# A change to a kernel

A Trainium2 kernel in raw Bass. Each change is traced through the code before it is run; then its result is given, and at the end why.

## The reference

~~~python
import numpy as np
import jax
import jax.numpy as jnp
def _softmax(x, axis=-1):
    return jax.nn.softmax(x, axis=axis)
def _gelu(x):
    return jax.nn.gelu(x, approximate=True)
def _silu(x):
    return jax.nn.silu(x)
def _sigmoid(x):
    return jax.nn.sigmoid(x)
def _layernorm(x, axis=-1, eps=1e-5):
    m = jnp.mean(x, axis=axis, keepdims=True)
    v = jnp.var(x, axis=axis, keepdims=True)
    return (x - m) / jnp.sqrt(v + eps)
def _scatter_add(tgt, idx, src, axis=0):
    return tgt.at[idx].add(src)
def _segment_sum(src, seg, n):
    return jax.ops.segment_sum(src, seg, n)
kernel_name = 'mk_adj_preln_d1_adj_256_60d84c'
def setup_inputs(seed: int = 0):
    np.random.seed(seed)
    _w = jnp.asarray
    def _rec_inputs():
        import jax
        import jax.numpy as jnp
        _gk = jax.random.key(seed)
        x = -0.0005207 + 1.001 * jax.random.normal(jax.random.fold_in(_gk, 1), (8192, 256), jnp.float32)
        _a = jax.random.bernoulli(jax.random.fold_in(_gk, 2), 0.00390625, (8192, 8192))
        adj = _a.astype(jnp.int32)
        return x, adj
    x, adj = _rec_inputs()
    def _L0_gnn_setup():
        import jax, jax.numpy as jnp
        import numpy as np
        NEG_INF = -9000000000000000.0
        key = jax.random.key(seed)
        k1, k2, k3, k4 = jax.random.split(key, 4)
        N, F = (8192, 256)
        node = jax.random.normal(k1, (N, F), dtype=jnp.float32)
        adj = jax.random.randint(k2, (N, N), 0, 2, dtype=jnp.int32)
        W = jax.random.normal(k3, (F, F), dtype=jnp.float32) * (1.0 / np.sqrt(F))
        a = jax.random.normal(k4, (2 * F, 1), dtype=jnp.float32) * (1.0 / np.sqrt(F))
        return {'node': node, 'adj': adj, 'W': W, 'a': a}
    _L0_gnn_all = _L0_gnn_setup()
    _L0_gnn_in = {k: v for k, v in _L0_gnn_all.items() if k in ('W', 'a', )}
    del _L0_gnn_all
    return {
        "x": x,
        "adj": adj,
        "L0_gnn_W": _L0_gnn_in["W"],
        "L0_gnn_a": _L0_gnn_in["a"],
    }
def reference(x, adj, L0_gnn_W, L0_gnn_a):
    import jax
    import jax.numpy as jnp
    def _L0_gnn_ref(node, adj, W, a):
        import jax, jax.numpy as jnp
        import numpy as np
        NEG_INF = -9000000000000000.0
        h = node @ W
        Fdim = W.shape[0]
        s1 = h @ a[:Fdim, 0]
        s2 = h @ a[Fdim:, 0]
        e = jax.nn.leaky_relu(s1[:, None] + s2[None, :], negative_slope=0.01)
        e = jnp.where(adj > 0, e, jnp.float32(NEG_INF))
        att = jax.nn.softmax(e, axis=1)
        return h + att @ node
    h = jnp.maximum(_layernorm(x, axis=-1), 0.0)
    x = x + _L0_gnn_ref(h, adj, L0_gnn_W, L0_gnn_a)
    return x
_drawn_inputs = setup_inputs
def setup_inputs(seed=0):
    import zlib
    import numpy as np
    out = dict(_drawn_inputs(seed))
    spreads = {}
    factors = {}
    for name, (base, spread) in spreads.items():
        noise = np.random.default_rng([zlib.crc32(name.encode()), seed]).standard_normal(out[name].shape)
        drawn = base * np.exp(spread * noise) if base else spread * noise
        out[name] = jnp.asarray(drawn.astype(out[name].dtype))
    for name, factor in factors.items():
        out[name] = (out[name] * factor).astype(out[name].dtype)
    return out
~~~

## The kernel

This version passes the check below. Parts that the changes do not touch are left out, as marked.

~~~python
from contextlib import ExitStack
import concourse.bass as bass
from concourse import mybir
P = 128
EPS = 1e-5
SLOPE = 0.01
TINY = 1e-30
LOWEST_SUM = 2.0 ** -70
NO_EDGE = -1e38
ALU = mybir.AluOpType
ACT = mybir.ActivationFunctionType
AX_X = mybir.AxisListType.X
F32 = mybir.dt.float32
F32R = mybir.dt.float32r
I32 = mybir.dt.int32
def gat_layer(nc: bass.Bass, x: bass.AP, adj_t: bass.AP, w: bass.AP, a: bass.AP, out: bass.AP):
    N, F = x.shape
    T = N // P
    NB, _, _, IB = adj_t.shape
    TB = IB // P
    FD = F + 2
    KF = F // P
    G = 4
    XS = 4
    NG = T // G
    NI = NG // XS
    PG = G // 2
    U = 8
    Q = T // U
    HS = 4
    LS = 2
    assert TB == 8 and G * F == IB and PG == 2 and NI >= 3 and Q >= 3
    x_t = x.rearrange("(t p) f -> p t f", p=P)
    out_t = out.rearrange("(t p) f -> p t f", p=P)
    adj_flat = adj_t.rearrange("b t p i -> p (b t) i")
    NP = T // 2
    s1_dram = nc.dram_tensor("s1_rows", [T, P], F32, kind="Internal").ap()
    r_dram = nc.dram_tensor("r_rows", [T, P], F32, kind="Internal").ap()
    with ExitStack() as ctx:
        def sb(name, shape, dt):
            return ctx.enter_context(nc.sbuf_tensor(name, shape, dt))
        def sem(name):
            return ctx.enter_context(nc.semaphore(name))
        node_hi = sb("node_hi", [P, T, FD], F32R)
        with nc.sbuf_tensor("x_sb", [P, T, F], F32) as x_sb:
            pass
        node_lo = sb("node_lo", [P, T, F], F32R)
        ring = sb("ring", [P, U, IB], I32)
        w_buf = sb("w_buf", [P, LS, IB], F32)
        p_hi = sb("p_hi", [P, HS, IB], F32R)
        p_lo = sb("p_lo", [P, LS, IB], F32R)
        r_buf = sb("r_buf", [P, 2, IB], F32)
        wx = sb("wx", [P, KF, FD], F32)
        acc = sb("acc", [P, TB, FD], F32)
        f1 = sb("f1", [P, T], F32)
        f2 = sb("f2", [P, T], F32)
        neg_f1 = sb("neg_f1", [P, T], F32)
        s_cols = sb("s_cols", [P, T, 2], F32)
        tmp = sb("tmp", [P, 2, T], F32)
        ident = sb("ident", [P, P], F32)
        s2_max = sb("s2_max", [P, 2], F32)
# ... lines 62 to 68 left out
        denom = sb("denom", [P, 2, TB], F32)
        lowest = sb("lowest", [P, TB], F32)
        too_low = sb("too_low", [P, 2], F32)
        second_pass = sb("second_pass", [P, 1], I32)
        psum = ctx.enter_context(nc.psum_tensor("psum", [P, 8, 512], F32))
        ring_f = ring[:, :, :].bitcast(F32)
        ones = node_hi[:, :, F:FD]
        xh_dram = nc.dram_tensor("x_plus_hw", [N, F], F32, kind="Internal").ap().rearrange("(t p) f -> p t f", p=P)
# ... lines 77 to 82 left out
        r_turned = r_buf[0:T, 1, 0:P]
        r_cols = tmp[:, 1, :]
        mean_diff, squares, square_diff, rs0, newton = (nrm[:, n, :] for n in range(5))
        s1, s2 = s_cols[:, :, 0], s_cols[:, :, 1]
# ... lines 87 to 107 left out
        turned = sem("turned")
        node_t_ready = sem("node_t_ready")
        h_ready = sem("h_ready")
        h_used = sem("h_used")
        s2_max_ready = sem("s2_max_ready")
        c_ready = sem("c_ready")
        arguments_ready = sem("arguments_ready")
        exps_ready = sem("exps_ready")
        factors_ready = sem("factors_ready")
        r_ready = sem("r_ready")
        row_loaded = [sem(f"row_loaded{slot}") for slot in range(2)]
        adj_loaded = [sem(f"adj_loaded{u}") for u in range(U // 2)]
        w_ready = sem("w_ready")
        t_ready = sem("t_ready")
        p_hi_ready = sem("p_hi_ready")
        p_lo_ready = sem("p_lo_ready")
        step_done = sem("step_done")
        acc_ready = sem("acc_ready")
        acc_free = sem("acc_free")
        denom_done = sem("denom_done")
        scaled = sem("scaled")
        acc_stored = sem("acc_stored")
        lowest_done = sem("lowest_done")
        too_low_ready = sem("too_low_ready")
        second_pass_ready = sem("second_pass_ready")
        rows_stored = sem("rows_stored")
# ... lines 134 to 152 left out
        def _(sp):
            def load_x(g, s):
                sp.dma_start(x_sb[:, bass.ts(g, G), :], x_t[:, bass.ts(g, G), :]).then_inc(x_loaded[s], 16)
# ... lines 156 to 165 left out
            def load_adj(u, n=0):
                sp.dma_start(ring[:, 2 * u:2 * u + 2, :],
                             adj_flat[:, bass.ts(n * (U // 2) + u, 2), :]).then_inc(adj_loaded[u], 16)
            for u in range((U - XS) // 2):
                load_adj(u)
            def store_xh(g, s):
                sp.wait_ge(h_used, 2 + (g + 1) * PG)
                sp.dma_start(out_t[:, bass.ts(g, G), :], xh[s]).then_inc(xh_stored[s], 16)
                sp.dma_start(xh_dram[:, bass.ts(g, G), :], xh[s]).then_inc(xh_stored[s], 16)
            with sp.Fori(0, NI) as i:
                for s in range(XS):
                    store_xh(i * XS + s, s)
            for u in range((U - XS) // 2, U // 2):
                for s in (2 * u - (U - XS), 2 * u + 1 - (U - XS)):
                    sp.wait_ge(xh_stored[s], 32 * NI)
                load_adj(u)
            with sp.Fori(1, NB * Q) as n:
                for u in range(U // 2):
                    sp.wait_ge(p_lo_ready, n * U + (2 * u + 2 - U))
                    load_adj(u, n)
            sp.wait_ge(second_pass_ready, 1)
            with sp.If(sp.value_load(second_pass[0:1, 0:1]) > 0):
                sp.wait_ge(acc_stored, 16 * (NB + 1))
                sp.dma_start(s1_dram.rearrange("t p -> p t"), s1, allow_slow_non_contiguous=True).then_inc(rows_stored, 16)
                sp.wait_ge(rows_stored, 16)
                with sp.Fori(0, NB) as b:
                    sp.dma_start(s1_row, s1_dram.rearrange("t p -> (t p)")[bass.ts(b, IB)].partition_broadcast(P))\
                        .then_inc(s1_row_loaded, 16)
                    sp.dma_start(xh_rows, xh_dram[:, bass.ts(b, TB), :]).then_inc(xh_rows_loaded, 16)
                    for half in range(2):
                        with sp.Fori(0, NP) as n:
                            sp.wait_ge(pair_used, (2 * b + half) * NP + n + 1)
                            sp.dma_start(ring[:, 0:2, :], adj_flat[:, bass.ts(b * NP + n, 2), :])\
                                .then_inc(pair_loaded, 16)
                    sp.wait_ge(rows_ready, b + 1)
                    sp.dma_start(out_t[:, bass.ts(b, TB), :], acc[:, :, 0:F]).then_inc(rows_stored, 16)
                sp.wait_ge(rows_stored, 16 * (NB + 1))
        @block.gpsimd
        def _(pool):
            nc.gpsimd.memset(ident[:, :], 0.0).then_inc(ident_ready, 1)
            pool.wait_ge(ident_ready, 1)
            nc.gpsimd.affine_select(out=ident[:, :], in_=ident[:, :], compare_op=ALU.not_equal, fill=1.0, base=0,
                                    pattern=[[-1, P]], channel_multiplier=1).then_inc(ident_ready, 1)
            nc.gpsimd.memset(ones.bitcast(F32), 1.0).then_inc(ones_ready, 1)
            def low_node(g, s):
                pool.wait_ge(hi_ready, g + 1)
                pool.wait_ge(h_used, 2 + (g + 1) * PG)
                nc.gpsimd.tensor_tensor(node_lo[:, bass.ts(g, G), :], node[s],
                                        node_hi[:, bass.ts(g, G), 0:F].bitcast(F32), ALU.subtract).then_inc(lo_ready, 1)
# ... lines 215 to 217 left out
            for s in range(XS - 1):
                low_node((NI - 1) * XS + s, s)
            pool.wait_ge(s2_max_ready, 1)
            nc.gpsimd.partition_all_reduce(s2_max[:, 1:2], s2_max[:, 0:1], P, bass.bass_isa.ReduceOp.max)\
                .then_inc(c_ready, 1)
            low_node(NG - 1, XS - 1)
            def load_row(b, slot):
                pool.dma_start(r_buf[:, slot, :], r_dram.rearrange("t p -> (t p)")[bass.ts(b, IB)].partition_broadcast(P))\
                    .then_inc(row_loaded[slot], 16)
            def add_out(b):
                pool.wait_ge(scaled, b + 1)
                pool.dma_start(out_t[:, bass.ts(b, TB), :], acc[:, :, 0:F], accum_op=ALU.add).then_inc(acc_stored, 16)
            pool.wait_ge(acc_free, 1)
            pool.dma_start(r_dram, r_turned).then_inc(acc_stored, 16)
            pool.wait_ge(acc_stored, 16)
            pool.wait_ge(r_ready, 2)
            load_row(1, 1)
            for s in range(XS):
                pool.wait_ge(xh_stored[s], 32 * NI)
            with pool.Fori(0, NB // 2 - 1) as i:
                for slot in range(2):
                    pool.wait_ge(w_ready, (2 * i + slot + 1) * T)
                    load_row(2 * i + slot + 2, slot)
                    add_out(2 * i + slot)
            add_out(NB - 2)
            add_out(NB - 1)
            pool.wait_ge(lowest_done, 2)
            nc.gpsimd.partition_all_reduce(too_low[:, 1:2], too_low[:, 0:1], P, bass.bass_isa.ReduceOp.max)\
                .then_inc(too_low_ready, 1)
            pool.wait_ge(acc_stored, 16 * (NB + 1))
            pool.wait_ge(second_pass_ready, 1)
            with pool.If(pool.value_load(second_pass[0:1, 0:1]) > 0):
                with pool.Fori(0, NB) as b:
                    pool.wait_ge(candidates_done, (b + 1) * (3 * T + 1))
                    nc.gpsimd.tensor_tensor(ident[:, 0:1], ident[:, 0:1], ident[:, 1:2], ALU.add)
                    nc.gpsimd.partition_all_reduce(work2, row_max, P, bass.bass_isa.ReduceOp.max)\
                        .then_inc(row_max_ready, 1)
        @block.scalar
        def _(act):
            def root(g, s):
                act.wait_ge(var_ready, g + 1)
                nc.scalar.activation(std[:, s % 2, :], var_eps[:, s % 2, :], ACT.Sqrt).then_inc(std_ready, 1)
            def nodes(g, s, free=True):
                if free:
                    act.wait_ge(lo_ready, g - (XS - 1))
                act.wait_ge(norm_ready, g + 1)
                for k in range(G):
                    nc.scalar.activation(node[s][:, k, :], x_sb[:, bass.ds(g * G + k, 1), :].rearrange("p o f -> p (o f)"), ACT.Relu, bias=shift[:, s, k:k + 1],
                                         scale=rstd[:, s, k:k + 1]).then_inc(node_ready, 1)
            def high_node(g, s):
                act.wait_ge(node_ready, (g + 1) * G)
                nc.scalar.activation(node_hi[:, bass.ts(g, G), 0:F], node[s], ACT.Copy).then_inc(hi_ready, 1)
            def copy_turned(g, pair):
                act.wait_ge(turned, g * PG + pair + 1)
                nc.scalar.activation(node_t[pair], psum[:, pair, :], ACT.Copy).then_inc(node_t_ready, 1)
            def group(g, s, ahead=3, free=True):
                copy_turned(g, 0)
                if ahead >= 1:
                    nodes(g + 1, (s + 1) % XS, free)
                copy_turned(g, 1)
                if ahead >= 1:
                    high_node(g + 1, (s + 1) % XS)
                if ahead >= 3:
                    root(g + 3, s + 3)
            root(0, 0)
            nodes(0, 0, False)
            root(1, 1)
            high_node(0, 0)
            root(2, 2)
            act.wait_ge(wx_ready, KF * 2)
            for s in range(XS):
                group(s, s, free=(s + 1 >= XS))
            with act.Fori(1, NI - 1) as i:
                for s in range(XS):
                    group(i * XS + s, s)
            for s in range(XS):
                group((NI - 1) * XS + s, s, XS - 1 - s)
            act.wait_ge(arguments_ready, 2)
            nc.scalar.activation(f1[:, :], tmp[:, 0, :], ACT.Exp).then_inc(exps_ready, 1)
            nc.scalar.activation(f2[:, :], tmp[:, 0, :], ACT.Exp, scale=SLOPE).then_inc(exps_ready, 1)
            nc.scalar.activation(r_cols, r_cols, ACT.Exp, scale=SLOPE - 1.0).then_inc(exps_ready, 1)
            act.wait_ge(factors_ready, 3)
            def weights(step, jt, k, row, free=True):
                if free:
                    act.wait_ge(t_ready, step - 1)
                nc.scalar.activation(w_buf[:, k % LS, :], r_buf[:, row, :], ACT.Relu, bias=neg_f1[:, bass.ts(jt, 1)],
                                     scale=f2[:, bass.ts(jt, 1)]).then_inc(w_ready, 1)
            def high(step, k, free=True):
                act.wait_ge(t_ready, step + 1)
                if free:
                    act.wait_ge(step_done, step - (HS - 1))
                nc.scalar.activation(p_hi[:, k % HS, :], ring_f[:, k, :], ACT.Relu).then_inc(p_hi_ready, 1)
            def take_out(b):
                for it in range(TB):
                    if it < TB - 1:
                        act.wait_ge(acc_ready, b * (TB - 1) + it + 1)
                    else:
                        act.wait_ge(step_done, (b + 1) * T)
                    if it == 0:
                        act.wait_ge(acc_stored, 16 * (b + 1))
                    nc.scalar.activation(acc[:, it, :], psum[:, it, 0:FD], ACT.Copy).then_inc(acc_free, 1)
            def block_of_rows(b, row, first=False):
                if first:
                    act.wait_ge(acc_free, TB)
                else:
                    act.wait_ge(row_loaded[row], (b + row) * 8)
                weights(b * T, 0, 0, row, not first)
                for k in range(U):
                    weights(b * T + k + 1, k + 1, k + 1, row, not first or k >= 1)
                    high(b * T + k, k, not first or k >= HS)
                    if k == 1 and not first:
                        take_out(b - 1)
                with act.Fori(1, Q - 1) as q:
                    for k in range(U):
                        weights(b * T + q * U + k + 1, q * U + k + 1, k + 1, row)
                        high(b * T + q * U + k, k)
                for k in range(U):
                    if k < U - 1:
                        weights(b * T + (T - U) + k + 1, T - U + k + 1, k + 1, row)
                    high(b * T + (T - U) + k, k)
            block_of_rows(0, 0, first=True)
            block_of_rows(1, 1)
            with act.Fori(1, NB // 2) as i:
                block_of_rows(i * 2, 0)
                block_of_rows(i * 2 + 1, 1)
            take_out(NB - 1)
            act.wait_ge(second_pass_ready, 1)
            with act.If(act.value_load(second_pass[0:1, 0:1]) > 0):
                act.wait_ge(tile_done, 1)
                nc.scalar.activation(node_sums, psum[:, 0, 0:F], ACT.Copy).then_inc(banks_taken, 1)
                with act.Fori(0, NB) as b:
                    with act.Fori(0, T) as jt:
                        act.wait_ge(logits_done, 4 * (b * T + jt) + 4)
                        nc.scalar.activation(exps, work2, ACT.Exp).then_inc(exps_done, 1)
                        act.wait_ge(weights_done, b * T + jt + 1)
                        act.wait_ge(tile_done, b * T + jt + 1)
                        nc.scalar.activation(p_hi[:, 0, :], weights2, ACT.Copy).then_inc(weights_hi_ready, 1)
                    act.wait_ge(tile_done, (b + 1) * T + 1)
                    act.wait_ge(rows_stored, 16 * (b + 1))
                    for it in range(TB):
                        nc.scalar.activation(acc[:, it, :], psum[:, it, 0:FD], ACT.Copy).then_inc(banks_taken, 1)
        @block.vector
        def _(dve):
            nc.vector.memset(s2_max[:, :], 0.0).then_inc(h_used, 2)
            nc.vector.memset(lowest[:, :], 1.0)
            def variance(g, s, loaded):
                dve.wait_ge(x_loaded[s], loaded)
                for k in range(G):
                    last = nc.vector.bn_stats(stats[:, k, :], x_sb[:, bass.ds(g * G + k, 1), :].rearrange("p o f -> p (o f)"))
                last.then_inc(stats_done, 1)
                dve.wait_ge(stats_done, g + 1)
                nc.vector.tensor_tensor(mean_diff, stats[:, :, 1], stats[:, :, 4], ALU.subtract)
                nc.vector.tensor_tensor(mean_sum[:, s % 2, :], stats[:, :, 1], stats[:, :, 4], ALU.add)
                nc.vector.tensor_tensor(squares, stats[:, :, 2], stats[:, :, 5], ALU.add).then_inc(moments_done, 1)
                dve.wait_ge(moments_done, g * 2 + 1)
                nc.vector.scalar_tensor_tensor(out=square_diff, in0=mean_diff, scalar=0.25, in1=mean_diff,
                                               op0=ALU.mult, op1=ALU.mult)
                nc.vector.tensor_scalar(squares, squares, 1.0 / F, EPS, ALU.mult, ALU.add).then_inc(moments_done, 1)
                dve.wait_ge(moments_done, g * 2 + 2)
                nc.vector.tensor_tensor(var_eps[:, s % 2, :], squares, square_diff, ALU.add).then_inc(var_ready, 1)
            def scales(g, s):
                dve.wait_ge(std_ready, g + 1)
                nc.vector.reciprocal(rs0, std[:, s % 2, :]).then_inc(newton_done, 1)
                dve.wait_ge(newton_done, g * 4 + 1)
                nc.vector.scalar_tensor_tensor(out=newton, in0=rs0, scalar=-0.5, in1=rs0, op0=ALU.mult,
                                               op1=ALU.mult).then_inc(newton_done, 1)
                dve.wait_ge(newton_done, g * 4 + 2)
                nc.vector.tensor_tensor(newton, newton, var_eps[:, s % 2, :], ALU.mult).then_inc(newton_done, 1)
                dve.wait_ge(newton_done, g * 4 + 3)
                nc.vector.scalar_tensor_tensor(out=rstd[:, s, :], in0=newton, scalar=1.5, in1=rs0, op0=ALU.add,
                                               op1=ALU.mult).then_inc(newton_done, 1)
                dve.wait_ge(newton_done, g * 4 + 4)
                nc.vector.scalar_tensor_tensor(out=shift[:, s, :], in0=mean_sum[:, s % 2, :], scalar=-0.5,
                                               in1=rstd[:, s, :], op0=ALU.mult, op1=ALU.mult)\
                    .then_inc(norm_ready, 1)
            def take_h(g, s, pair, stored=None):
                if stored is not None:
                    dve.wait_ge(xh_stored[s], stored)
                banks = slice(4 + 2 * pair, 6 + 2 * pair)
                dve.wait_ge(h_ready, g * PG + pair + 1)
                nc.vector.tensor_copy(s_cols[:, bass.ts(g * PG + pair, 2), :], psum[:, banks, F:FD])
                nc.vector.tensor_tensor(xh[s][:, 2 * pair:2 * pair + 2, :], psum[:, banks, 0:F],
                                        x_sb[:, bass.ts(g * PG + pair, 2), :], ALU.add).then_inc(h_used, 1)
            variance(0, 0, 16)
            dve.wait_ge(weights_loaded, 32)
            for k in range(KF):
                for s in range(2):
                    nc.vector.tensor_tensor_reduce(out=products[:, 2 * k + s, :], in0=wx[:, k, 0:F], in1=a_row[:, s, :], scale=1.0,
                                                   scalar=0.0, op0=ALU.mult, op1=ALU.add,
                                                   accum_out=wx[:, k, F + s:F + s + 1]).then_inc(wx_ready, 1)
            scales(0, 0)
            for s in range(1, XS):
                variance(s, s, 16)
                if s < XS - 1:
                    scales(s, s)
            def group(g, s, stored=None, loaded=None, ahead=4):
                take_h(g, s, 0, stored)
                if ahead >= 4:
                    variance(g + 4, s, loaded)
                take_h(g, s, 1)
                if ahead >= 3:
                    scales(g + 3, (s + 3) % XS)
            for s in range(XS):
# ... lines 421 to 423 left out
                    group(i * XS + s, s, 32 * i, 16 * (i + 2))
            for s in range(XS):
                group((NI - 1) * XS + s, s, 32 * (NI - 1), ahead=XS - 1 - s)
            dve.wait_ge(h_used, 2 + NG * PG)
            nc.vector.tensor_reduce(s2_max[:, 0:1], s2, AX_X, ALU.max).then_inc(s2_max_ready, 1)
            dve.wait_ge(c_ready, 1)
            nc.vector.tensor_scalar(tmp[:, 0, :], s2, s2_max[:, 1:2], None, ALU.subtract).then_inc(arguments_ready, 1)
            nc.vector.tensor_scalar(tmp[:, 1, :], s1, s2_max[:, 1:2], 0.0, ALU.add, ALU.max)\
                .then_inc(arguments_ready, 1)
            dve.wait_ge(exps_ready, 3)
            nc.vector.tensor_scalar(neg_f1[:, :], f1[:, :], -0.5, None, ALU.mult).then_inc(factors_ready, 1)
            nc.vector.tensor_scalar(f2[:, :], f2[:, :], 0.5, None, ALU.mult).then_inc(factors_ready, 1)
            nc.vector.tensor_scalar(f1[:, :], f1[:, :], 0.5, None, ALU.mult).then_inc(factors_ready, 1)
            dve.wait_ge(r_ready, 1)
            nc.vector.tensor_copy(r_turned, psum[0:T, 0, 0:P]).then_inc(acc_free, 1)
            dve.wait_ge(r_ready, 2)
            nc.vector.tensor_copy(r_buf[:, 0, :].rearrange("p (o n) -> p o n", o=2), psum[:, 4:6, :])\
                .then_inc(acc_free, TB - 1)
            dve.wait_ge(factors_ready, 3)
            def masked(step, jt, k, loaded):
                dve.wait_ge(w_ready, step + 1)
                if k % 2 == 0:
                    dve.wait_ge(adj_loaded[k // 2], loaded)
                nc.vector.scalar_tensor_tensor(out=ring_f[:, k, :], in0=w_buf[:, k % LS, :],
                                               scalar=f1[:, bass.ts(jt, 1)], in1=ring[:, k, :], op0=ALU.add,
                                               op1=ALU.min).then_inc(t_ready, 1)
            def low(step, k, free=True):
                dve.wait_ge(p_hi_ready, step + 1)
                if free:
                    dve.wait_ge(step_done, step - (LS - 1))
                nc.vector.scalar_tensor_tensor(out=p_lo[:, k % LS, :], in0=ring_f[:, k, :], scalar=0.0,
                                               in1=p_hi[:, k % HS, :].bitcast(F32), op0=ALU.max, op1=ALU.subtract)\
                    .then_inc(p_lo_ready, 1)
            def normalise(b):
                dve.wait_ge(acc_free, (b + 2) * TB)
                nc.vector.tensor_tensor(lowest[:, :], lowest[:, :], acc[:, :, F], ALU.min)
                nc.vector.tensor_scalar(denom[:, 0, :], acc[:, :, F], TINY, None, ALU.max).then_inc(denom_done, 1)
                dve.wait_ge(denom_done, 2 * b + 1)
                nc.vector.reciprocal(denom[:, 1, :], denom[:, 0, :]).then_inc(denom_done, 1)
                dve.wait_ge(denom_done, 2 * b + 2)
                for it in range(TB):
                    last = nc.vector.tensor_scalar(acc[:, it, 0:F], acc[:, it, 0:F], denom[:, 1, it:it + 1], None,
                                                   ALU.mult)
                last.then_inc(scaled, 1)
            def block_of_rows(b, first):
                masked(b * T, 0, 0, 16 * (b * Q + 1))
                for k in range(U):
                    turn = b * Q + (2 if k == U - 1 else 1)
                    masked(b * T + k + 1, k + 1, (k + 1) % U, 16 * turn)
                    low(b * T + k, k, not first or k >= LS)
                    if k == 3 and not first:
                        normalise(b - 1)
                with dve.Fori(1, Q - 1) as q:
                    for k in range(U):
                        turn = b * Q + q + (2 if k == U - 1 else 1)
                        masked(b * T + q * U + k + 1, q * U + k + 1, (k + 1) % U, 16 * turn)
                        low(b * T + q * U + k, k)
                for k in range(U):
                    if k < U - 1:
                        masked(b * T + (T - U) + k + 1, T - U + k + 1, k + 1, 16 * (b * Q + Q))
                    low(b * T + (T - U) + k, k)
            block_of_rows(0, True)
            with dve.Fori(1, NB) as b:
                block_of_rows(b, False)
            normalise(NB - 1)
            nc.vector.tensor_reduce(too_low[:, 0:1], lowest[:, :], AX_X, ALU.min).then_inc(lowest_done, 1)
            dve.wait_ge(lowest_done, 1)
            nc.vector.tensor_scalar(too_low[:, 0:1], too_low[:, 0:1], LOWEST_SUM, None, ALU.is_lt)\
                .then_inc(lowest_done, 1)
            dve.wait_ge(too_low_ready, 1)
            nc.vector.tensor_copy(second_pass[:, :], too_low[:, 1:2]).then_inc(second_pass_ready, 1)
            dve.wait_ge(second_pass_ready, 1)
            with dve.If(dve.value_load(second_pass[0:1, 0:1]) > 0):
                nc.vector.memset(ones_square.bitcast(F32), 1.0).then_inc(ones_square_ready, 1)
                nc.vector.memset(work, 0.0).then_inc(pair_used, 1)
                with dve.Fori(0, NB) as b:
                    nc.vector.memset(row_max, NO_EDGE).then_inc(candidates_done, 1)
                    with dve.Fori(0, NP) as n:
                        dve.wait_ge(pair_loaded, 16 * (2 * b * NP + n + 1))
                        for k in range(2):
                            done = b * (3 * T + 1) + 1 + 3 * (2 * n + k)
                            dve.wait_ge(candidates_done, done)
                            nc.vector.tensor_scalar(gate, ring[:, k, :], 0.0, -2.0 * NO_EDGE, ALU.is_gt, ALU.mult)\
                                .then_inc(candidates_done, 1)
# ... lines 508 to 564 left out
        def _(pe):
            pe.wait_ge(ident_ready, 2)
            pe.wait_ge(wx_ready, KF * 2)
            def turn_pair(g, s, pair):
                pe.wait_ge(node_ready, g * G + 2 * pair + 2)
                for n in range(2 * KF):
                    k, kf = 2 * pair + n // KF, n % KF
                    last = nc.tensor.transpose(psum[:, pair, n * P:(n + 1) * P], node[s][:, k, kf * P:(kf + 1) * P],
                                               ident[:, :])
                last.then_inc(turned, 1)
            def product(g, pair):
                pe.wait_ge(node_t_ready, g * PG + pair + 1)
                pe.wait_ge(h_used, g * PG + pair + 1)
                for n in range(2 * KF):
                    k, kf = n // KF, n % KF
                    last = nc.tensor.matmul(psum[:, 4 + 2 * pair + k, 0:FD], node_t[pair][:, n * P:(n + 1) * P],
                                            wx[:, kf, :], start=(kf == 0), stop=(kf == KF - 1))
                last.then_inc(h_ready, 1)
            turn_pair(0, 0, 0)
            with pe.Fori(0, NI - 1) as i:
# ... lines 585 to 593 left out
                if s + 1 < XS:
                    turn_pair(g + 1, s + 1, 0)
                product(g, 1)
            pe.wait_ge(exps_ready, 3)
            nc.tensor.transpose(psum[0:T, 0, 0:P], r_cols, ident[:, :]).then_inc(r_ready, 1)
            pe.wait_ge(acc_free, 1)
            for it in range(TB):
                last = nc.tensor.matmul(psum[:, 4 + it // 4, (it % 4) * P:(it % 4 + 1) * P],
                                        ident[0:T, it:it + 1].to_broadcast([T, P]), r_turned, start=True, stop=True)
            last.then_inc(r_ready, 1)
            pe.wait_ge(ones_ready, 1)
            pe.wait_ge(lo_ready, NG)
            def step(b, n, jt, k, first=False, last=False):
                hi, lo = (v[:, bass.ts(jt, 1), :].rearrange("p o f -> p (o f)") for v in (node_hi, node_lo))
                def high_products(it):
                    if first:
                        pe.wait_ge(acc_free, b * TB + it + 1)
                    p = p_hi[:, k % HS, it * P:(it + 1) * P]
                    nc.tensor.matmul(psum[:, it, 0:FD], p, hi, start=first, stop=False)
                    nc.tensor.matmul(psum[:, it, 0:F], p, lo, start=False, stop=False)
                def low_product(it):
                    return nc.tensor.matmul(psum[:, it, 0:FD], p_lo[:, k % LS, it * P:(it + 1) * P], hi, start=False,
                                            stop=last)
                pe.wait_ge(p_hi_ready, n + 1)
                if last:
                    pe.wait_ge(p_lo_ready, n + 1)
                    for it in range(TB):
                        high_products(it)
                        low_product(it).then_inc(acc_ready if it < TB - 1 else step_done, 1)
                    return
                for it in range(TB):
                    high_products(it)
                pe.wait_ge(p_lo_ready, n + 1)
                for it in range(TB):
                    mm = low_product(it)
                mm.then_inc(step_done, 1)
            with pe.Fori(0, NB) as b:
                for k in range(U):
# ... lines 632 to 635 left out
                for k in range(U):
                    step(b, b * T + (T - U) + k, T - U + k, k, last=(k == U - 1))
            pe.wait_ge(second_pass_ready, 1)
            with pe.If(pe.value_load(second_pass[0:1, 0:1]) > 0):
                def parts(jt):
                    return (v[:, bass.ds(jt, 1), :].rearrange("p o f -> p (o f)") for v in (node_hi, node_lo))
                def node_sum(jt, first=False, last=False):
                    hi, lo = parts(jt)
                    nc.tensor.matmul(psum[:, 0, 0:F], ones_square, hi[:, 0:F], start=first, stop=False)
                    return nc.tensor.matmul(psum[:, 0, 0:F], ones_square, lo, start=False, stop=last)
                def tile(b, jt, first=False, last=False):
                    hi, lo = parts(jt)
                    if first:
                        pe.wait_ge(banks_taken, b * TB + 1)
                    pe.wait_ge(weights_lo_ready, b * T + jt + 1)
                    for it in range(TB):
                        columns = slice(it * P, (it + 1) * P)
                        nc.tensor.matmul(psum[:, it, 0:FD], p_hi[:, 0, columns], hi, start=first, stop=False)
                        nc.tensor.matmul(psum[:, it, 0:F], p_hi[:, 0, columns], lo, start=False, stop=False)
                        mm = nc.tensor.matmul(psum[:, it, 0:FD], p_lo[:, 0, columns], hi, start=False, stop=last)
                    mm.then_inc(tile_done, 1)
# ... lines 657 to 666 left out
def kernel(x, adj, L0_gnn_W, L0_gnn_a):
# ... lines 668 to 680 left out
    args = [nc.dram_tensor(name, v.shape, mybir.dt.from_np(v.dtype), kind="ExternalInput").ap()
            for name, v in arrays.items()]
    out = nc.dram_tensor("out", (nodes, feats), F32, kind="ExternalOutput").ap()
# ... lines 684 to 687 left out
~~~

## The check

Each version is built for the chip and then run in the instruction-level simulator with its race detector on. The run must end, and the outputs must be finite and agree with the reference within bounds. A version can fail by a data race, a semaphore race, a deadlock, NaN or inf, wrong values, a read of memory that it has not written, or a refusal by the build. The simulator fills memory that was never written with NaN and refuses most reads of bytes that still belong to an earlier tile.

## Change 1, to the kernel above

~~~diff
--- before.py
+++ after.py
@@ -108,6 +108,7 @@
         turned = sem("turned")
         node_t_ready = sem("node_t_ready")
         h_ready = sem("h_ready")
+        s_ready = sem("s_ready")
         h_used = sem("h_used")
         s2_max_ready = sem("s2_max_ready")
         c_ready = sem("c_ready")
@@ -115,6 +116,10 @@
         exps_ready = sem("exps_ready")
         factors_ready = sem("factors_ready")
         r_ready = sem("r_ready")
+        row_copied = sem("row_copied")
+        first_w_ready = sem("first_w_ready")
+        first_t_ready = sem("first_t_ready")
+        half_hi_ready = sem("half_hi_ready")
         row_loaded = [sem(f"row_loaded{slot}") for slot in range(2)]
         adj_loaded = [sem(f"adj_loaded{u}") for u in range(U // 2)]
         w_ready = sem("w_ready")
@@ -127,6 +132,7 @@
         denom_done = sem("denom_done")
         scaled = sem("scaled")
         acc_stored = sem("acc_stored")
+        odd_scaled = sem("odd_scaled")
         lowest_done = sem("lowest_done")
         too_low_ready = sem("too_low_ready")
         second_pass_ready = sem("second_pass_ready")
@@ -185,7 +191,7 @@
                     load_adj(u, n)
             sp.wait_ge(second_pass_ready, 1)
             with sp.If(sp.value_load(second_pass[0:1, 0:1]) > 0):
-                sp.wait_ge(acc_stored, 16 * (NB + 1))
+                sp.wait_ge(acc_stored, 16 * (NB + 2))
                 sp.dma_start(s1_dram.rearrange("t p -> p t"), s1, allow_slow_non_contiguous=True).then_inc(rows_stored, 16)
                 sp.wait_ge(rows_stored, 16)
                 with sp.Fori(0, NB) as b:
@@ -230,7 +236,7 @@
             pool.wait_ge(acc_free, 1)
             pool.dma_start(r_dram, r_turned).then_inc(acc_stored, 16)
             pool.wait_ge(acc_stored, 16)
-            pool.wait_ge(r_ready, 2)
+            pool.wait_ge(r_ready, 3)
             load_row(1, 1)
             for s in range(XS):
                 pool.wait_ge(xh_stored[s], 32 * NI)
@@ -240,11 +246,16 @@
                     load_row(2 * i + slot + 2, slot)
                     add_out(2 * i + slot)
             add_out(NB - 2)
-            add_out(NB - 1)
-            pool.wait_ge(lowest_done, 2)
+            for half in range(2):
+                tiles = slice(half * TB // 2, (half + 1) * TB // 2)
+                pool.wait_ge(scaled, NB + half)
+                pool.wait_ge(odd_scaled, half + 1)
+                pool.dma_start(out_t[:, (NB - 1) * TB + tiles.start:(NB - 1) * TB + tiles.stop, :],
+                               acc[:, tiles, 0:F], accum_op=ALU.add).then_inc(acc_stored, 16)
+            pool.wait_ge(lowest_done, 3)
             nc.gpsimd.partition_all_reduce(too_low[:, 1:2], too_low[:, 0:1], P, bass.bass_isa.ReduceOp.max)\
                 .then_inc(too_low_ready, 1)
-            pool.wait_ge(acc_stored, 16 * (NB + 1))
+            pool.wait_ge(acc_stored, 16 * (NB + 2))
             pool.wait_ge(second_pass_ready, 1)
             with pool.If(pool.value_load(second_pass[0:1, 0:1]) > 0):
                 with pool.Fori(0, NB) as b:
@@ -270,43 +281,62 @@
             def copy_turned(g, pair):
                 act.wait_ge(turned, g * PG + pair + 1)
                 nc.scalar.activation(node_t[pair], psum[:, pair, :], ACT.Copy).then_inc(node_t_ready, 1)
-            def group(g, s, ahead=3, free=True):
+            def group(g, s, ahead=3, free=True, first=False):
                 copy_turned(g, 0)
                 if ahead >= 1:
                     nodes(g + 1, (s + 1) % XS, free)
                 copy_turned(g, 1)
                 if ahead >= 1:
                     high_node(g + 1, (s + 1) % XS)
+                if first:
+                    root(2, 2)
                 if ahead >= 3:
                     root(g + 3, s + 3)
             root(0, 0)
             nodes(0, 0, False)
             root(1, 1)
             high_node(0, 0)
-            root(2, 2)
             act.wait_ge(wx_ready, KF * 2)
             for s in range(XS):
-                group(s, s, free=(s + 1 >= XS))
+                group(s, s, free=(s + 1 >= XS), first=(s == 0))
             with act.Fori(1, NI - 1) as i:
                 for s in range(XS):
                     group(i * XS + s, s)
             for s in range(XS):
                 group((NI - 1) * XS + s, s, XS - 1 - s)
+            act.wait_ge(arguments_ready, 1)
+            nc.scalar.activation(r_cols, r_cols, ACT.Exp, scale=SLOPE - 1.0).then_inc(exps_ready, 1)
             act.wait_ge(arguments_ready, 2)
             nc.scalar.activation(f1[:, :], tmp[:, 0, :], ACT.Exp).then_inc(exps_ready, 1)
             nc.scalar.activation(f2[:, :], tmp[:, 0, :], ACT.Exp, scale=SLOPE).then_inc(exps_ready, 1)
-            nc.scalar.activation(r_cols, r_cols, ACT.Exp, scale=SLOPE - 1.0).then_inc(exps_ready, 1)
             act.wait_ge(factors_ready, 3)
             def weights(step, jt, k, row, free=True):
                 if free:
                     act.wait_ge(t_ready, step - 1)
                 nc.scalar.activation(w_buf[:, k % LS, :], r_buf[:, row, :], ACT.Relu, bias=neg_f1[:, bass.ts(jt, 1)],
                                      scale=f2[:, bass.ts(jt, 1)]).then_inc(w_ready, 1)
-            def high(step, k, free=True):
-                act.wait_ge(t_ready, step + 1)
+            def first_weights():
+                for half in range(2):
+                    act.wait_ge(r_ready, 2 + half)
+                    nc.scalar.activation(w_buf[:, 0, half * IB // 2:(half + 1) * IB // 2], psum[:, 4 + half, :],
+                                         ACT.Relu, bias=neg_f1[:, 0:1], scale=f2[:, 0:1]).then_inc(first_w_ready, 1)
+                act.wait_ge(row_copied, 2)
+            def high(step, k, free=True, opens=False, first=False):
+                if first:
+                    act.wait_ge(first_t_ready, 1)
+                else:
+                    act.wait_ge(t_ready, step + 1)
                 if free:
                     act.wait_ge(step_done, step - (HS - 1))
-                nc.scalar.activation(p_hi[:, k % HS, :], ring_f[:, k, :], ACT.Relu).then_inc(p_hi_ready, 1)
+                if opens:
+                    nc.scalar.activation(p_hi[:, k % HS, 0:IB // 2], ring_f[:, k, 0:IB // 2], ACT.Relu)\
+                        .then_inc(half_hi_ready, 1)
+                    if first:
+                        act.wait_ge(t_ready, 1)
+                    nc.scalar.activation(p_hi[:, k % HS, IB // 2:IB], ring_f[:, k, IB // 2:IB], ACT.Relu)\
+                        .then_inc(p_hi_ready, 1)
+                else:
+                    nc.scalar.activation(p_hi[:, k % HS, :], ring_f[:, k, :], ACT.Relu).then_inc(p_hi_ready, 1)
             def take_out(b):
                 for it in range(TB):
                     if it < TB - 1:
@@ -318,15 +348,17 @@
                     nc.scalar.activation(acc[:, it, :], psum[:, it, 0:FD], ACT.Copy).then_inc(acc_free, 1)
             def block_of_rows(b, row, first=False):
                 if first:
-                    act.wait_ge(acc_free, TB)
+                    first_weights()
                 else:
                     act.wait_ge(row_loaded[row], (b + row) * 8)
-                weights(b * T, 0, 0, row, not first)
+                    weights(b * T, 0, 0, row)
                 for k in range(U):
-                    weights(b * T + k + 1, k + 1, k + 1, row, not first or k >= 1)
-                    high(b * T + k, k, not first or k >= HS)
                     if k == 1 and not first:
                         take_out(b - 1)
+                        high(b * T + k, k)
+                    weights(b * T + k + 1, k + 1, k + 1, row, not first or k >= 1)
+                    if k != 1 or first:
+                        high(b * T + k, k, not first or k >= HS, opens=(k == 0), first=(first and k == 0))
                 with act.Fori(1, Q - 1) as q:
                     for k in range(U):
                         weights(b * T + q * U + k + 1, q * U + k + 1, k + 1, row)
@@ -340,7 +372,13 @@
             with act.Fori(1, NB // 2) as i:
                 block_of_rows(i * 2, 0)
                 block_of_rows(i * 2 + 1, 1)
-            take_out(NB - 1)
+            act.wait_ge(acc_stored, 16 * NB)
+            for half in range(2):
+                act.wait_ge(denom_done, 2 * (NB - 1) + 2 * (half + 1))
+                for it in (half * (TB // 2) + 1, half * (TB // 2) + 3):
+                    last = nc.scalar.activation(acc[:, it, 0:F], psum[:, it, 0:F], ACT.Copy,
+                                                scale=denom[:, 1, it:it + 1])
+                last.then_inc(odd_scaled, 1)
             act.wait_ge(second_pass_ready, 1)
             with act.If(act.value_load(second_pass[0:1, 0:1]) > 0):
                 act.wait_ge(tile_done, 1)
@@ -390,31 +428,36 @@
                 nc.vector.scalar_tensor_tensor(out=shift[:, s, :], in0=mean_sum[:, s % 2, :], scalar=-0.5,
                                                in1=rstd[:, s, :], op0=ALU.mult, op1=ALU.mult)\
                     .then_inc(norm_ready, 1)
-            def take_h(g, s, pair, stored=None):
+            def take_h(g, s, pair, stored=None, last=False):
                 if stored is not None:
                     dve.wait_ge(xh_stored[s], stored)
                 banks = slice(4 + 2 * pair, 6 + 2 * pair)
                 dve.wait_ge(h_ready, g * PG + pair + 1)
-                nc.vector.tensor_copy(s_cols[:, bass.ts(g * PG + pair, 2), :], psum[:, banks, F:FD])
+                nc.vector.tensor_copy(s_cols[:, bass.ts(g * PG + pair, 2), :], psum[:, banks, F:FD])\
+                    .then_inc(s_ready, 1)
+                if last:
+                    dve.wait_ge(s_ready, NG * PG)
+                    nc.vector.tensor_reduce(s2_max[:, 0:1], s2, AX_X, ALU.max).then_inc(s2_max_ready, 1)
                 nc.vector.tensor_tensor(xh[s][:, 2 * pair:2 * pair + 2, :], psum[:, banks, 0:F],
                                         x_sb[:, bass.ts(g * PG + pair, 2), :], ALU.add).then_inc(h_used, 1)
             variance(0, 0, 16)
+            scales(0, 0)
             dve.wait_ge(weights_loaded, 32)
             for k in range(KF):
                 for s in range(2):
                     nc.vector.tensor_tensor_reduce(out=products[:, 2 * k + s, :], in0=wx[:, k, 0:F], in1=a_row[:, s, :], scale=1.0,
                                                    scalar=0.0, op0=ALU.mult, op1=ALU.add,
                                                    accum_out=wx[:, k, F + s:F + s + 1]).then_inc(wx_ready, 1)
-            scales(0, 0)
-            for s in range(1, XS):
-                variance(s, s, 16)
-                if s < XS - 1:
-                    scales(s, s)
+            variance(1, 1, 16)
+            scales(1, 1)
+            variance(2, 2, 16)
+            variance(3, 3, 16)
+            scales(2, 2)
             def group(g, s, stored=None, loaded=None, ahead=4):
                 take_h(g, s, 0, stored)
                 if ahead >= 4:
                     variance(g + 4, s, loaded)
-                take_h(g, s, 1)
+                take_h(g, s, 1, last=(ahead == 0))
                 if ahead >= 3:
                     scales(g + 3, (s + 3) % XS)
             for s in range(XS):
@@ -424,22 +467,28 @@
                     group(i * XS + s, s, 32 * i, 16 * (i + 2))
             for s in range(XS):
                 group((NI - 1) * XS + s, s, 32 * (NI - 1), ahead=XS - 1 - s)
-            dve.wait_ge(h_used, 2 + NG * PG)
-            nc.vector.tensor_reduce(s2_max[:, 0:1], s2, AX_X, ALU.max).then_inc(s2_max_ready, 1)
             dve.wait_ge(c_ready, 1)
-            nc.vector.tensor_scalar(tmp[:, 0, :], s2, s2_max[:, 1:2], None, ALU.subtract).then_inc(arguments_ready, 1)
             nc.vector.tensor_scalar(tmp[:, 1, :], s1, s2_max[:, 1:2], 0.0, ALU.add, ALU.max)\
                 .then_inc(arguments_ready, 1)
+            nc.vector.tensor_scalar(tmp[:, 0, :], s2, s2_max[:, 1:2], None, ALU.subtract).then_inc(arguments_ready, 1)
+            dve.wait_ge(r_ready, 1)
+            nc.vector.tensor_copy(r_turned, psum[0:T, 0, 0:P]).then_inc(acc_free, 1)
             dve.wait_ge(exps_ready, 3)
             nc.vector.tensor_scalar(neg_f1[:, :], f1[:, :], -0.5, None, ALU.mult).then_inc(factors_ready, 1)
             nc.vector.tensor_scalar(f2[:, :], f2[:, :], 0.5, None, ALU.mult).then_inc(factors_ready, 1)
             nc.vector.tensor_scalar(f1[:, :], f1[:, :], 0.5, None, ALU.mult).then_inc(factors_ready, 1)
-            dve.wait_ge(r_ready, 1)
-            nc.vector.tensor_copy(r_turned, psum[0:T, 0, 0:P]).then_inc(acc_free, 1)
-            dve.wait_ge(r_ready, 2)
-            nc.vector.tensor_copy(r_buf[:, 0, :].rearrange("p (o n) -> p o n", o=2), psum[:, 4:6, :])\
-                .then_inc(acc_free, TB - 1)
             dve.wait_ge(factors_ready, 3)
+            def first_masked():
+                for half in range(2):
+                    columns = slice(half * IB // 2, (half + 1) * IB // 2)
+                    dve.wait_ge(r_ready, 2 + half)
+                    nc.vector.tensor_copy(r_buf[:, 0, columns], psum[:, 4 + half, :]).then_inc(row_copied, 1)
+                    dve.wait_ge(first_w_ready, half + 1)
+                    if half == 0:
+                        dve.wait_ge(adj_loaded[0], 16)
+                    nc.vector.scalar_tensor_tensor(out=ring_f[:, 0, columns], in0=w_buf[:, 0, columns],
+                                                   scalar=f1[:, 0:1], in1=ring[:, 0, columns], op0=ALU.add,
+                                                   op1=ALU.min).then_inc(first_t_ready if half == 0 else t_ready, 1)
             def masked(step, jt, k, loaded):
                 dve.wait_ge(w_ready, step + 1)
                 if k % 2 == 0:
@@ -466,7 +515,10 @@
                                                    ALU.mult)
                 last.then_inc(scaled, 1)
             def block_of_rows(b, first):
-                masked(b * T, 0, 0, 16 * (b * Q + 1))
+                if first:
+                    first_masked()
+                else:
+                    masked(b * T, 0, 0, 16 * (b * Q + 1))
                 for k in range(U):
                     turn = b * Q + (2 if k == U - 1 else 1)
                     masked(b * T + k + 1, k + 1, (k + 1) % U, 16 * turn)
@@ -485,9 +537,27 @@
             block_of_rows(0, True)
             with dve.Fori(1, NB) as b:
                 block_of_rows(b, False)
-            normalise(NB - 1)
+            dve.wait_ge(acc_stored, 16 * NB)
+            for half in range(2):
+                banks = slice(half * TB // 2, (half + 1) * TB // 2)
+                if half == 0:
+                    dve.wait_ge(acc_ready, (NB - 1) * (TB - 1) + TB // 2)
+                else:
+                    dve.wait_ge(step_done, NB * T)
+                done = 2 * (NB - 1 + half)
+                nc.vector.tensor_scalar(denom[:, 0, banks], psum[:, banks, F], TINY, None, ALU.max)\
+                    .then_inc(denom_done, 1)
+                dve.wait_ge(denom_done, done + 1)
+                nc.vector.reciprocal(denom[:, 1, banks], denom[:, 0, banks]).then_inc(denom_done, 1)
+                dve.wait_ge(denom_done, done + 2)
+                for it in (banks.start, banks.start + 2):
+                    last = nc.vector.tensor_scalar(acc[:, it, 0:F], psum[:, it, 0:F], denom[:, 1, it:it + 1], None,
+                                                   ALU.mult)
+                last.then_inc(scaled, 1)
+            nc.vector.tensor_tensor(lowest[:, :], lowest[:, :], psum[:, :, F], ALU.min).then_inc(lowest_done, 1)
+            dve.wait_ge(lowest_done, 1)
             nc.vector.tensor_reduce(too_low[:, 0:1], lowest[:, :], AX_X, ALU.min).then_inc(lowest_done, 1)
-            dve.wait_ge(lowest_done, 1)
+            dve.wait_ge(lowest_done, 2)
             nc.vector.tensor_scalar(too_low[:, 0:1], too_low[:, 0:1], LOWEST_SUM, None, ALU.is_lt)\
                 .then_inc(lowest_done, 1)
             dve.wait_ge(too_low_ready, 1)
@@ -594,13 +664,14 @@
                 if s + 1 < XS:
                     turn_pair(g + 1, s + 1, 0)
                 product(g, 1)
-            pe.wait_ge(exps_ready, 3)
+            pe.wait_ge(exps_ready, 1)
             nc.tensor.transpose(psum[0:T, 0, 0:P], r_cols, ident[:, :]).then_inc(r_ready, 1)
             pe.wait_ge(acc_free, 1)
             for it in range(TB):
                 last = nc.tensor.matmul(psum[:, 4 + it // 4, (it % 4) * P:(it % 4 + 1) * P],
                                         ident[0:T, it:it + 1].to_broadcast([T, P]), r_turned, start=True, stop=True)
-            last.then_inc(r_ready, 1)
+                if it % 4 == 3:
+                    last.then_inc(r_ready, 1)
             pe.wait_ge(ones_ready, 1)
             pe.wait_ge(lo_ready, NG)
             def step(b, n, jt, k, first=False, last=False):
@@ -614,7 +685,10 @@
                 def low_product(it):
                     return nc.tensor.matmul(psum[:, it, 0:FD], p_lo[:, k % LS, it * P:(it + 1) * P], hi, start=False,
                                             stop=last)
-                pe.wait_ge(p_hi_ready, n + 1)
+                if first:
+                    pe.wait_ge(half_hi_ready, b + 1)
+                else:
+                    pe.wait_ge(p_hi_ready, n + 1)
                 if last:
                     pe.wait_ge(p_lo_ready, n + 1)
                     for it in range(TB):
@@ -622,6 +696,8 @@
                         low_product(it).then_inc(acc_ready if it < TB - 1 else step_done, 1)
                     return
                 for it in range(TB):
+                    if first and it == TB // 2:
+                        pe.wait_ge(p_hi_ready, n + 1)
                     high_products(it)
                 pe.wait_ge(p_lo_ready, n + 1)
                 for it in range(TB):
~~~

### Trace

1. Hunks in order.
 - Semaphores s_ready, row_copied, first_w_ready, first_t_ready, half_hi_ready and odd_scaled are added.
 - SP and Pool: the acc_stored targets become 16*(NB+2), the r_ready wait becomes 3, the last add_out is split into halves, and lowest_done becomes 3.
 - ACT start: root(2,2) moves into group 0. The Exp of r_cols goes first, after arguments_ready 1.
 - ACT row start: first_weights reads PSUM banks 4 and 5 into w_buf slot 0. high may run in halves. take_out moves ahead of weights at k=1.
 - ACT end: the last take_out becomes scaled copies of the odd banks.
 - DVE: take_h signals s_ready and performs the s2 maximum early. scales and variance are reordered. The r_turned copy moves up, the r_buf copy moves into first_masked, and the last normalise reads PSUM.
 - PE: the exps_ready wait becomes 1, r_ready is raised per bank, and half_hi_ready is used when first.

2. Normalisation start. DVE runs variance(0), scales(0), wx, variance(1), scales(1), variance(2), variance(3), scales(2).
 - scales(2) waits std_ready 3, raised by root(2,2). ACT reaches that after copy_turned(0,1), and root waits var_ready 3, met by variance(2).
 - Could this be a cycle? nodes(1) needs norm_ready 2 from scales(1), which needs only root(1). The h_used waits of the first products are met by the memset's `.then_inc(h_used, 2)`. PE's part of the loop is partly left out, but no printed wait closes a cycle.
 - variance(3) writes var_eps slot 1 after scales(1) has passed newton_done 4*1+3, before which the read of that slot is only queued. The chain `dve.wait_ge(newton_done, g * 4 + 4)` orders it.

3. Maximum and exponentials. s_ready receives one increment per take_h, NG*PG in all, and only the last call waits for that total, so every s_cols column is written first.
 - s2_max[:, 0:1] is then written, and Pool waits s2_max_ready 1.
 - arguments_ready 1 now means tmp[:, 1, :], which is r_cols, and DVE signals it first. ACT raises exps_ready 1 for that same buffer, which PE transposes. The order agrees.
 - r_ready goes 1 (transpose), 2 (after it=3, bank 4) and 3 (after it=7, bank 5). Pool overwrites r_buf slot 1 only after 3, when PE has read r_turned.

4. First row of arguments. ACT waits `act.wait_ge(r_ready, 2 + half)` and reads psum[:, 4 + half, :]. DVE waits `dve.wait_ge(r_ready, 2 + half)` and copies the same bank.
 - Nothing orders these two reads. The Trainium skill's PSUM page says that ScalarE and VectorE reads of one bank and quadrant at once raise a collision. Both only read, so whether the simulator's detector objects is not shown. This is a possible B, met early.
 - PE meanwhile writes bank 5 while bank 4 is read, which is a different bank.

5. acc_free. Before the change, the r_turned copy gave 1 and the r_buf copy gave `.then_inc(acc_free, TB - 1)`, 8 in all. The new r_buf copies give `.then_inc(row_copied, 1)` instead. Which waits rested on the removed 7?
 - PE high_products, not in any hunk: `if first: pe.wait_ge(acc_free, b * TB + it + 1)`. At b=0, it=0 needs 1 and passes. it=1 needs 2, and acc_free holds 1.
 - The call that passes first is partly left out (kernel), but the group needs start=first, and high_products is the only accumulation opener printed in `step`.
 - The only other increments of acc_free are in take_out, one per bank. The first take_out(0) is in ACT's block_of_rows(1, 1), behind all of block 0.

6. Could ACT reach take_out(0) while PE stands at it=1? In block 0, high at k=4 has free true: `not first or k >= HS`, so it waits step_done >= 4 - 3 = 1.
 - step_done comes from the last low_product of PE's step 0, which is behind the stuck high_products(1). ACT therefore cannot pass high(4).
 - DVE's low(2) also waits step_done >= 1. The three engines stop in a cycle with acc_free at 1.

7. w_ready, checked independently. weights(0) used to give w_ready 1. first_weights signals only first_w_ready (1 and 2), and for first the call `weights(b * T, 0, 0, row)` is skipped.
 - masked(1) waits w_ready >= 2. weights(1) gives 1. weights(2) waits t_ready >= 1, met by first_masked's second half, and gives 2. masked(1) runs late, but on valid data.
 - Middle trip: masked(n) needs weights(n+1), which waits t_ready >= n, met by masked(n-1). The lag holds without a cycle while a further weight remains in the block.
 - Last trip: masked(T-1) waits w_ready >= T, but block 0 gives only T-1. The next weights call is in block 1, after ACT's high(T-1), which waits t_ready >= T, raised by masked(T-1). This is a second cycle, later than the first.
 - Nothing visible raises w_ready in place of the missing increment.

8. First high. ACT's first half waits first_t_ready 1 and raises half_hi_ready; the second waits t_ready 1 and raises p_hi_ready.
 - PE takes banks 0 to 3 after half_hi_ready b+1 and the rest after p_hi_ready n+1. The columns 0:512 and 512:1024 match the it ranges, so this data path is ordered.
 - In first_masked the read of w_buf is ordered by `dve.wait_ge(first_w_ready, half + 1)`, and adj_loaded[0] at 16 covers ring slot 0.
 - Before weights may overwrite slot 0, step 2 waits t_ready >= 1.

9. The take_out move for b >= 1: before high(b*T+1), ACT takes out block b-1, and PE's first step of block b needs those banks. weights(b*T+1) and high(b*T) precede it, so PE has its operand. No new cycle follows here.

10. Tail. DVE reads banks 0 to 3 after acc_ready (NB-1)*7 + 4, and banks 4 to 7 after step_done NB*T.
 - denom_done in the loop ends at 2*(NB-1); the halves raise it to +2 and +4, which ACT waits for.
 - acc_stored reaches 16*NB after r_dram and NB-1 add_outs, so acc is free to be overwritten. scaled reaches NB and NB+1, matching Pool.
 - normalise(b) still waits acc_free >= (b+2)*TB, which shows that the base of 8 is still assumed: block 0 would give 1 + 8 = 9 against 16.

11. Weighing. The lost acc_free increments stop PE at block 0, it=1, on every schedule, and the lost w_ready increment would stop ACT and DVE at the end of block 0 as well. The unordered reads of banks 4 and 5 come earlier, but they are two reads and only possibly reported. The forecast is a deadlock in the first step of block 0.

Verdict before the run: it deadlocks (chance of passing: 3 in 100).

### Result

The version failed with a data race.

~~~text
PsumBankConflict: PSUM bank conflict (core 0): Activation READ(psum) and the earlier DVE READ(psum) both use PSUM bank 4, partitions 0-31, and nothing orders them: the earlier instruction is DVE instruction #322 and engine Activation is only synchronized with DVE instructions through #321.
Prior Instruction I-2785 : DVE TensorCopy wait:S[r_ready]>=2 out=[dt.float32@r_buf_set:[[2048, 128], [1, 512]]] in=[dt.float32@psum_set+2048:[[4096, 128], [1, 512]]]  update:S[row_copied]++1
Current Instruction I-941 : ACT Activation wait:S[r_ready]>=2 out=[dt.float32@w_buf_set:[[2048, 128], [1, 512]]] in=[dt.float32@psum_set+2048:[[4096, 128], [1, 512]], dt.float32@neg_f1_set:[[64, 128], [1, 1]], dt.float32@f2_set:[[64, 128], [1, 1]], 0] func=ActivationFunctionType.Relu  update:S[first_w_ready]++1
~~~

## Trying a fix

Step 4 found it: Activation I-941 and DVE I-2785 read bank 4 behind r_ready>=2, unordered. The final `lowest` read meets ACT's odd-bank copies likewise. Steps 5 to 7 name the missing seven acc_free and one w_ready increments. This repair orders both reads and restores both counts.

~~~diff
--- before.py
+++ after.py
@@ -117,5 +117,4 @@
         factors_ready = sem("factors_ready")
         r_ready = sem("r_ready")
-        row_copied = sem("row_copied")
         first_w_ready = sem("first_w_ready")
         first_t_ready = sem("first_t_ready")
@@ -318,8 +317,8 @@
             def first_weights():
                 for half in range(2):
-                    act.wait_ge(r_ready, 2 + half)
+                    act.wait_ge(acc_free, (half + 1) * (TB // 2))
                     nc.scalar.activation(w_buf[:, 0, half * IB // 2:(half + 1) * IB // 2], psum[:, 4 + half, :],
-                                         ACT.Relu, bias=neg_f1[:, 0:1], scale=f2[:, 0:1]).then_inc(first_w_ready, 1)
-                act.wait_ge(row_copied, 2)
+                                         ACT.Relu, bias=neg_f1[:, 0:1], scale=f2[:, 0:1])\
+                        .then_inc(first_w_ready if half == 0 else w_ready, 1)
             def high(step, k, free=True, opens=False, first=False):
                 if first:
@@ -483,6 +482,7 @@
                     columns = slice(half * IB // 2, (half + 1) * IB // 2)
                     dve.wait_ge(r_ready, 2 + half)
-                    nc.vector.tensor_copy(r_buf[:, 0, columns], psum[:, 4 + half, :]).then_inc(row_copied, 1)
-                    dve.wait_ge(first_w_ready, half + 1)
+                    nc.vector.tensor_copy(r_buf[:, 0, columns], psum[:, 4 + half, :])\
+                        .then_inc(acc_free, TB // 2 - 1 + half)
+                    dve.wait_ge(first_w_ready if half == 0 else w_ready, 1)
                     if half == 0:
                         dve.wait_ge(adj_loaded[0], 16)
@@ -555,4 +555,5 @@
                                                    ALU.mult)
                 last.then_inc(scaled, 1)
+            dve.wait_ge(odd_scaled, 2)
             nc.vector.tensor_tensor(lowest[:, :], lowest[:, :], psum[:, :, F], ALU.min).then_inc(lowest_done, 1)
             dve.wait_ge(lowest_done, 1)
~~~

acc_free now reads 1, 4 and 8, so each ACT read follows DVE's copy and PE's eight opening waits can pass. The second half raises w_ready to 1, which restores T increments per block. The wait for odd_scaled 2 depends on denom_done alone, so it closes no cycle. PE's writes to banks 4 and 5 follow ACT through half_hi_ready. The remaining risk is an alias in the left-out views that the earlier first writes now meet. Chance of passing: 84 in 100.

The patched version passed the check.

The run bears out that the patched version is free of the race and of both stops found in steps 5 to 7; it was not run on a chip. The patch cures the fault. ACT's first reads now follow DVE's copies. The `odd_scaled` wait was not tested alone, and it gives up overlap with ACT's last copies. The forecast's "depends on denom_done alone" is false: ACT also waits `act.wait_ge(acc_stored, 16 * NB)`. DVE has passed the same wait before its own tail, so there is still no cycle.

## Why change 1 failed

The deciding rule is the Trainium skill's PSUM page: two engines must not use one bank and quadrant at once, reads against reads included.

The earlier kernel was protected because DVE alone read this first row from banks 4 and 5, and ACT read `r_buf` after `act.wait_ge(acc_free, TB)`.

A run of the failing version on the chip could go wrong too: that page measures the pairing as raising a collision, with colliding readers mostly getting wrong data when the reads overlap.

The trace in hindsight. Step 4 found the pair and the rule, writing "Nothing orders these two reads", then weakened it with "Both only read" although the page it cited counts such reads. Step 11 ranked it as "only possibly reported". The missing order needs no lucky schedule, and these reads precede PE's first accumulation step, so the race is met before the deadlock.

The arithmetic of steps 5 to 7 holds, but no run showed either stop: `acc_free` stays at 1 and `w_ready` is one short. In the patched version the copies add 3 and 4, giving 1+3+4=8 with the `r_turned` copy, and ACT's second half raises `w_ready`.

Step 10 missed another pair under the same rule: `nc.vector.tensor_tensor(lowest[:, :], lowest[:, :], psum[:, :, F], ALU.min)` has no wait on `odd_scaled`, while ACT reads banks 5 and 7 in its last half (not run). The patched version waits `odd_scaled` 2 before it.

To carry over. When a change lets one engine use a PSUM bank and 32-partition quadrant that another engine also uses, look for an order between the two accesses, by one semaphore or a chain of them. A wait of both on the same producer does not order them, and two reads need the order as well.
